# A change to a kernel

A Trainium2 kernel in raw Bass. Each change is traced through the code before it is run; then its result is given, and at the end why.

## The inputs

From the reference program:

~~~python
kernel_name = 'mk_flamingo_gated_d2_seqx_r8_4bec26'
~~~

The reference program's inputs, by name, type and shape:

~~~text
x: float32 [8, 128, 256]
ctx_2048: float32 [8, 128, 256]
g_xattn: float32 [2]
g_ffn: float32 [2]
L0_xattn_time_decay: float32 [256]
L0_xattn_time_first: float32 [256]
L0_ffn_w_gate: float32 [1024, 256]
L0_ffn_w_up: float32 [1024, 256]
L0_ffn_w_down: float32 [256, 1024]
L1_xattn_w: float32 [256]
L1_xattn_u: float32 [256]
L1_ffn_w_gate_up: float32 [1408, 256]
L1_ffn_w_down: float32 [256, 704]
~~~

## The kernel

This version passes the check below.

~~~python
import numpy as np
import concourse.bass as bass
from concourse import mybir
from contextlib import ExitStack
def flamingo_gated_kernel(nc, x_in, ctx_t, chan, eye, w0, w1_gu, w1_dn, scales, out):
    f32, f16, bf16 = mybir.dt.float32, mybir.dt.float16, mybir.dt.bfloat16
    ALU, ACT, AX = mybir.AluOpType, mybir.ActivationFunctionType, mybir.AxisListType
    B, T, C = x_in.shape
    NCH = C // 128
    TP = T + 1
    W2 = NCH * TP
    HID0 = w0.shape[2] // NCH
    NJ0 = HID0 // 128
    PH = w1_gu.shape[0]
    NJ1 = w1_gu.shape[2]
    HID1 = PH * NJ1
    HALF0, HALF1 = HID0 // 2, HID1 // 2
    ROUND = float(3 * 2 ** 22)
    MAGIC = ROUND + 0x6600
    OFF = -1536.0
    QMAX = 127.0
    LN_EPS = 1e-5
    RMS_EPS = 1e-6
    MIN0 = 1e-5
    MIN1 = 1e-8
    L = B
    ctx = ExitStack()
    with ctx:
        def sb(name, shape, dt=f32):
            return ctx.enter_context(nc.sbuf_tensor(name, shape, dt))
        def pb(name, shape, dt=f32):
            return ctx.enter_context(nc.psum_tensor(name, shape, dt))
        def sem(name):
            return ctx.enter_context(nc.semaphore(name))
        X = sb("X", [128, B, C])
        V = sb("V", [128, B, NCH, TP])
        CH = sb("CH", [128, 12])
        I32 = sb("I32", [128, 128])
        I16 = sb("I16", [128, 128], f16)
        ones = sb("ones", [128, 2 * T])
        minus_half = sb("minus_half", [128, 1])
        minus_one = sb("minus_one", [128, 1])
        magic = sb("magic", [128, 1])
        unround = sb("unround", [128, 1])
        W0 = sb("W0", [128, 3, NCH * HID0])
        W0q = sb("W0q", [128, 3, NCH * HID0], bf16)
        W1 = sb("W1", [PH, 2, NJ1, C])
        W1m = sb("W1m", [PH, 2, 2, C])
        W1q = sb("W1q", [128, NCH * 2, PH, NJ1], bf16)
        D1 = sb("D1", [128, NCH, HID1])
        D1m = sb("D1m", [128, NCH, HID1])
        D1q = sb("D1q", [PH, NJ1, C], bf16)
        S1 = sb("S1", [PH, 2 * NJ1])
        R1 = sb("R1", [PH, 2 * NJ1])
        SD = sb("SD", [128, NCH])
        RD = sb("RD", [128, NCH])
        S1b = sb("S1b", [128, 4, HALF1])
        SDb = sb("SDb", [128, C])
        wexp = sb("wexp", [128, NCH])
        dec = sb("dec", [128, 2, NCH])
        UAB = sb("UAB", [128, 2, 2, NCH])
        AB = sb("AB", [128, 2, 2, 2, NCH])
        DIA = sb("DIA", [128, 2, 2, 2, NCH, 128])
        gate = sb("gate", [128, 4])
        DEC = sb("DEC", [128, 2, 2, NCH, TP])
        wabs = sb("wabs", [128, 6])
        wsum = sb("wsum", [128, 3])
        wmean = sb("wmean", [128, 3])
        wscale = sb("wscale", [128, 3])
        wworth = sb("wworth", [128, 6])
        absdump = sb("absdump", [128, HID0])
        ST6 = sb("ST6", [128, 2, 6])
        MV = sb("MV", [128, 2, 2])
        VE = sb("VE", [128, 2, 1])
        RSTD = sb("RSTD", [128, 2, 1])
        K = sb("K", [128, 2, C])
        EG = sb("EG", [128, 2, 2, NCH * TP])
        SC = sb("SC", [128, 2, 2, NCH * TP])
        LN = sb("LN", [128, 2, C])
        R0 = sb("R0", [128, 2, C])
        NR = sb("NR", [128, 2, 2, C])
        Y = sb("Y", [128, 2, C])
        FST6 = sb("FST6", [128, 2, 6])
        FMV = sb("FMV", [128, 2, 2])
        XC = sb("XC", [128, 2, C])
        AX1 = sb("AX1", [128, 2, 1])
        RX1 = sb("RX1", [128, 2, 1])
        QS1 = sb("QS1", [128, 2, 1])
        P1 = sb("P1", [128, 2, 8])
        P2 = sb("P2", [128, 2, 8])
        QX = sb("QX", [128, 2, C])
        XQ = sb("XQ", [128, 2, C], bf16)
        GS = sb("GS", [128, 2, HALF1])
        US = sb("US", [128, 2, HALF1])
        SIL = sb("SIL", [128, 2, HALF0])
        H = sb("H", [128, 2, HID0])
        SQ = sb("SQ", [128, HID0])
        SS = sb("SS", [128, 2, 1])
        AX2 = sb("AX2", [128, 2, 1])
        RX2 = sb("RX2", [128, 2, 1])
        QS2 = sb("QS2", [128, 2, 1])
        HM = sb("HM", [128, 2, HID0])
        HQ = sb("HQ", [128, 2, NJ0, 128], bf16)
        OS = sb("OS", [128, 2, C])
        pP = [pb(f"pP{h}", [128, 2, 512]) for h in range(2)]
        pT = pb("pT", [128, 512])
        pO = pb("pO", [128, 512])
        pH32 = pb("pH32", [128, 2, C])
        pW = pb("pW", [128, 2, C])
        pH = pH32[:, :, :].rearrange("p k c -> p (k c)").bitcast(f16).rearrange("p (j n) -> p j n", j=NJ0)
        pT16 = pT[:, :].bitcast(f16)
        pK = [pT, pO]
        pND = [pH32, pW]
        pB = [pP[h][:, 0, :].bitcast(f16) for h in range(2)]
        pD = [pP[h][:, 1, :].bitcast(f16) for h in range(2)]
        s_chan, s_eye, s_x0, s_xr, s_v, s_vr, s_w1, s_d1, s_out = map(sem, (
            "chan_loaded", "eye_loaded", "x_first_loaded", "x_rest_loaded", "v_first_loaded", "v_rest_loaded",
            "w1_loaded", "d1_loaded", "out_stored"))
        s_w0 = [sem(f"w0_loaded_{name}") for name in ("gate", "up", "down")]
        s_pads, s_cst, s_ones, s_u, s_wexp, s_d, s_dec, s_gate, s_ab, s_gab, s_dia, s_i16, s_magic = map(sem, (
            "pads_set", "pool_constants", "ones_set", "u_split", "w_exp", "decay_exp", "decay_tiles", "gates_tanh",
            "ab_exp", "ab_gated", "ab_diagonals", "eye16_ready", "magic_set"))
        s_abs, s_wsum, s_wtot, s_wmean, s_wscale, s_wworth, s_wA, s_w0q = map(sem, (
            "w0_abs", "w0_partial", "w0_total", "w0_mean", "w0_scale", "w0_worth", "w0_rounded",
            "w0_ternary"))
        s_wB = sem("w0_down_rounded")
        s_amx, s_scl, s_rcp, s_sout, s_sin = map(sem, (
            "w1_rowmax", "w1_rowscale", "w1_recip", "scales_stored", "scales_loaded"))
        s_w1m, s_w1t, s_w1q, s_d1m, s_d1t, s_d1q = map(sem, (
            "w1_rounded", "w1_transposed", "w1_quantised", "d1_rounded", "d1_transposed", "d1_quantised"))
        s_bn, s_mv, s_ve, s_rstd, s_k, s_kT, s_exp, s_ev, s_scan, s_nd, s_ln, s_r0, s_nr, s_y = map(sem, (
            "bn_done", "meanvar_ready", "var_eps", "rstd_ready", "k_ready", "kT_ready", "exp_ready", "ev_ready",
            "scan_done", "numden_ready", "ln_den", "recip_guess", "newton_residue", "y_ready"))
        s_xw = [sem(f"x_updated_wkv{layer}") for layer in range(2)]
        s_xf = [sem(f"x_updated_ffn{layer}") for layer in range(2)]
        s_fbn, s_fmv, s_xc, s_ax1, s_rx1, s_qs1, s_qx, s_xT, s_xq, s_mm, s_gs, s_sil, s_us, s_h = map(sem, (
            "ffn_bn_done", "ffn_meanvar", "x_centred", "x_absmax", "x_recip_absmax", "x_quant_scale", "x_rounded",
            "x_transposed", "x_quantised", "gateup_ready", "gate_scaled", "silu_ready", "up_scaled", "h_ready"))
        s_ax2, s_rx2, s_qs2, s_sq, s_hma, s_hmb, s_hT, s_hq, s_dn, s_os = map(sem, (
            "h_absmax", "h_recip_absmax", "h_quant_scale", "h_sumsq", "h_rounded_act", "h_rounded_pool",
            "h_transposed", "h_quantised", "down_ready", "down_scaled"))
        s_var, s_rg, s_m1, s_unit, s_usq, s_ms, s_hr, s_rg2, s_m2, s_deq = map(sem, (
            "x_var_eps", "x_rstd_over_guard", "x_magnitude", "x_unit", "x_unit_squared", "h_mean_square", "h_rrms",
            "h_unit_over_guard", "h_magnitude", "down_unit"))
        s_pausev, s_pausep = sem("vector_pauses"), sem("pool_pauses")
        block = ctx.enter_context(nc.Block())
        EDGE = 3
        def phases(eng, steps):
            for k, step in enumerate(steps):
                for i in range(EDGE):
                    if k:
                        steps[k - 1](L + i, L + i)
                    step(i, i)
                step(EDGE, EDGE)
                with eng.Fori(EDGE + 1, L - 1, 2) as s:
                    step(s, 4)
                    step(s + 1, 5)
            for i in range(EDGE):
                steps[-1](L + i, L + i)
        def has(m, lag):
            return 0 <= m - lag < L
        @block.sync
        def _(sp):
            xv = x_in.rearrange("b t c -> t b c")
            sp.dma_start(CH[:, :], chan).then_inc(s_chan, 16)
            sp.dma_start(X[:, 0:2, :], xv[:, 0:2, :]).then_inc(s_x0, 16)
            sp.dma_start(I32[:, :], eye).then_inc(s_eye, 16)
            sp.dma_start(V[:, 0:2, :, :], ctx_t[:, 0:2, :, :]).then_inc(s_v, 16)
            sp.dma_start(X[:, 2:B, :], xv[:, 2:B, :]).then_inc(s_xr, 16)
            sp.dma_start(V[:, 2:B, :, :], ctx_t[:, 2:B, :, :]).then_inc(s_vr, 16)
            for w in range(3):
                sp.dma_start(W0[:, w, :], w0[:, w, :]).then_inc(s_w0[w], 16)
            sp.dma_start(W1[:, :, :, :], w1_gu).then_inc(s_w1, 16)
            sp.dma_start(D1[:, :, :], w1_dn).then_inc(s_d1, 16)
            ng = 2 * HID1
            sp.wait_ge(s_scl, 2)
            sp.dma_start(scales[0:ng].rearrange("(h p j) -> p h j", h=2, j=NJ1),
                         S1[:, :].rearrange("p (h j) -> p h j", h=2)).then_inc(s_sout, 16)
            sp.dma_start(scales[ng:ng + C].rearrange("(p c) -> p c", c=NCH), SD[:, :]).then_inc(s_sout, 16)
            sp.wait_ge(s_sout, 32)
            sp.dma_start(S1b[:, :, :].rearrange("p q n -> p (q n)"),
                         scales[None, 0:ng].to_broadcast([128, ng])).then_inc(s_sin, 16)
            sp.dma_start(SDb[:, :], scales[None, ng:ng + C].to_broadcast([128, C])).then_inc(s_sin, 16)
            for b in range(B):
                sp.wait_ge(s_xf[1], b + 1)
                sp.dma_start(out[b, :, :], X[:, b, :]).then_inc(s_out, 16)
            sp.wait_ge(s_out, 16 * B)
        @block.gpsimd
        def _(pool):
            g = nc.gpsimd
            g.memset(EG[:, :, :, :], 1.0).then_inc(s_pads, 1)
            g.memset(minus_half[:, :], -0.5)
            g.memset(minus_one[:, :], -1.0)
            g.memset(DEC[:, :, :, :, :], 0.0).then_inc(s_cst, 1)
            pool.wait_ge(s_cst, 1)
            def wkv(layer):
                def step(s, m):
                    if has(m, 0):
                        p, t = m % 2, s + layer * L
                        done = t + 1
                        pool.wait_ge(s_mv, done)
                        pool.sem_inc(s_pausep, 1)
                        g.tensor_scalar(VE[:, p, :], MV[:, p, 1:2], 1.0, LN_EPS, ALU.mult, ALU.add).then_inc(s_ve, 1)
                        pool.wait_ge(s_ve, done)
                        g.tensor_tensor(RSTD[:, p, :], VE[:, p, :], minus_half[:, :], ALU.pow).then_inc(s_rstd, 1)
                    if has(m, 1):
                        p, t = (m - 1) % 2, s - 1 + layer * L
                        if layer == 0 and m == 1:
                            pool.wait_ge(s_v, 16)
                        if layer == 0 and m == 3:
                            pool.wait_ge(s_vr, 16)
                        v = V[:, s - 1, :, :].rearrange("p c t -> p (c t)")
                        pool.wait_ge(s_exp, t + 1)
                        g.tensor_tensor(EG[:, p, 0, :], EG[:, p, 1, :], v, ALU.mult).then_inc(s_ev, 1)
                    if has(m, 3):
                        p, t = (m - 3) % 2, s - 3 + layer * L
                        pool.wait_ge(s_y, t + 1)
                        g.tensor_tensor(X[:, s - 3, :], X[:, s - 3, :], Y[:, p, :], ALU.add).then_inc(s_xw[layer], 1)
                return step
            def ffn(layer):
                G = MIN0 if layer == 0 else MIN1 * QMAX
                def down_unit(s, m):
                    if has(m, 2):
                        p, t = (m - 2) % 2, s - 2 + layer * L
                        q = P2[:, p, :]
                        rg2 = q[:, 2:3] if layer == 0 else P1[:, p, 6:7]
                        pool.wait_ge(s_ax2, t + 1)
                        if layer == 0:
                            pool.wait_ge(s_rg2, t + 1)
                        else:
                            pool.wait_ge(s_unit, t + 1)
                        pool.sem_inc(s_pausep, 1)
                        g.tensor_scalar(q[:, 3:4], AX2[:, p, :], rg2, 1.0, ALU.mult, ALU.max).then_inc(s_m2, 1)
                        pool.wait_ge(s_m2, t + 1)
                        g.tensor_tensor(q[:, 4:5], q[:, 3:4], wworth[:, 2 + layer:3 + layer], ALU.mult).then_inc(s_deq, 1)
                def step(s, m):
                    if layer == 0 and m == 0:
                        pool.wait_ge(s_wworth, 1)
                    if has(m, 2) and layer == 0:
                        p, t = (m - 2) % 2, s - 2
                        q = P2[:, p, :]
                        pool.wait_ge(s_sq, t + 1)
                        pool.wait_ge(s_usq, t + 1)
                        pool.sem_inc(s_pausep, 1)
                        g.tensor_scalar(q[:, 0:1], SS[:, p, :], P1[:, p, 7:8], RMS_EPS * G * G, ALU.mult,
                                        ALU.add).then_inc(s_ms, 1)
                        pool.wait_ge(s_ms, t + 1)
                        g.tensor_tensor(q[:, 1:2], q[:, 0:1], minus_half[:, :], ALU.pow).then_inc(s_hr, 1)
                        pool.wait_ge(s_hr, t + 1)
                        g.tensor_tensor(q[:, 2:3], q[:, 1:2], P1[:, p, 6:7], ALU.mult).then_inc(s_rg2, 1)
                    if layer == 1:
                        down_unit(s, m)
                    if has(m, 0):
                        p, t = m % 2, s + layer * L
                        q = P1[:, p, :]
                        mul, add = (1.0 + RMS_EPS, RMS_EPS * LN_EPS) if layer == 0 else (1.0, LN_EPS)
                        pool.wait_ge(s_fmv, t + 1)
                        pool.sem_inc(s_pausep, 1)
                        g.tensor_scalar(q[:, 0:1], FMV[:, p, 1:2], mul * G * G, add * G * G, ALU.mult,
                                        ALU.add).then_inc(s_var, 1)
                        pool.wait_ge(s_var, t + 1)
                        g.tensor_tensor(q[:, 1:2], q[:, 0:1], minus_half[:, :], ALU.pow).then_inc(s_rg, 1)
                    if has(m, 2) and layer == 0:
                        p, t = (m - 2) % 2, s - 2
                        pool.wait_ge(s_qs2, t + 1)
                        pool.sem_inc(s_pausep, 1)
                        g.tensor_scalar(HM[:, p, HALF0:HID0], H[:, p, HALF0:HID0], QS2[:, p, :], MAGIC, ALU.mult,
                                        ALU.add).then_inc(s_hmb, 1)
                    if has(m, 1) and layer == 1:
                        p, t = (m - 1) % 2, s - 1 + L
                        for h in range(2):
                            pool.wait_ge(s_sil, 2 * t + h + 1)
                            pool.wait_ge(s_us, 2 * (s - 1) + h + 1)
                            pool.wait_ge(s_hT, t - 1)
                            g.tensor_tensor(H[:, p, h * HALF1:(h + 1) * HALF1], SIL[:, h, 0:HALF1], US[:, h, :],
                                            ALU.mult).then_inc(s_h, 1)
                    if layer == 0:
                        down_unit(s, m)
                    if has(m, 0):
                        p, t = m % 2, s + layer * L
                        q = P1[:, p, :]
                        pool.wait_ge(s_ax1, t + 1)
                        pool.wait_ge(s_rg, t + 1)
                        pool.sem_inc(s_pausep, 1)
                        g.tensor_scalar(q[:, 2:3], AX1[:, p, :], q[:, 1:2], 1.0, ALU.mult, ALU.max).then_inc(s_m1, 1)
                        pool.wait_ge(s_m1, t + 1)
                        if layer == 0:
                            g.tensor_tensor(q[:, 5:6], q[:, 2:3], wworth[:, 0:1], ALU.mult)
                            g.tensor_tensor(q[:, 6:7], q[:, 2:3], wworth[:, 1:2], ALU.mult).then_inc(s_unit, 1)
                            pool.wait_ge(s_unit, t + 1)
                            pool.sem_inc(s_pausep, 1)
                            g.tensor_scalar(q[:, 7:8], q[:, 6:7], q[:, 6:7], G * G / HID0, ALU.mult, ALU.mult).then_inc(s_usq, 1)
                        else:
                            g.tensor_tensor(q[:, 5:6], q[:, 2:3], wworth[:, 4:5], ALU.mult)
                            g.tensor_tensor(q[:, 6:7], q[:, 2:3], wworth[:, 5:6], ALU.mult).then_inc(s_unit, 1)
                return step
            def with_weights(step):
                def both(s, m):
                    step(s, m)
                    if m == 0:
                        pool.wait_ge(s_wscale, 1)
                        pool.sem_inc(s_pausep, 1)
                        g.tensor_scalar(W0[:, 2, :], W0[:, 2, :], wscale[:, 2:3], ROUND, ALU.mult,
                                        ALU.add).then_inc(s_wB, 1)
                return both
            def with_d1(step):
                def both(s, m):
                    step(s, m)
                    if m == 1:
                        pool.wait_ge(s_rcp, 2)
                        pool.wait_ge(s_d1, 16)
                        for c in range(NCH):
                            g.tensor_scalar(D1m[:, c, :], D1[:, c, :], RD[:, c:c + 1], MAGIC, ALU.mult,
                                            ALU.add).then_inc(s_d1m, 1)
                return both
            phases(pool, [wkv(0), with_weights(ffn(0)), with_d1(wkv(1)), ffn(1)])
        @block.scalar
        def _(act):
            a = nc.scalar
            act.wait_ge(s_chan, 16)
            a.activation(wexp[:, :], CH[:, 0:2], ACT.Exp).then_inc(s_wexp, 1)
            act.wait_ge(s_wexp, 1)
            a.activation(dec[:, 0, :], wexp[:, :], ACT.Exp, scale=-1.0)
            a.activation(dec[:, 1, :], CH[:, 4:6], ACT.Exp).then_inc(s_d, 1)
            a.activation(gate[:, 0:2], CH[:, 8:10], ACT.Tanh, scale=-1.0)
            a.activation(gate[:, 2:4], CH[:, 10:12], ACT.Tanh).then_inc(s_gate, 1)
            act.wait_ge(s_u, 1)
            a.activation(AB[:, :, 0, :, :], UAB[:, :, :, :], ACT.Exp).then_inc(s_ab, 1)
            def wkv(layer, weights):
                def step(s, m):
                    if m == 0:
                        a.preload_act_table_set("natural_log_exp_and_others")
                    if m == 1:
                        act.wait_ge(s_pads, 1)
                    if has(m, 1):
                        p, t = (m - 1) % 2, s - 1 + layer * L
                        act.wait_ge(s_kT, t + 1)
                        a.activation(EG[:, p, 1, :].rearrange("p (c t) -> p c t", c=NCH)[:, :, 1:TP],
                                     pK[p][:, 0:C].rearrange("p (c t) -> p c t", c=NCH), ACT.Exp).then_inc(s_exp, 1)
                    weights(s, m)
                    if has(m, 2):
                        p, t = (m - 2) % 2, s - 2 + layer * L
                        act.wait_ge(s_nd, t + 1)
                        a.activation(LN[:, p, :], pND[p][:, 1, :], ACT.Ln).then_inc(s_ln, 1)
                        act.wait_ge(s_ln, t + 1)
                        a.activation(R0[:, p, :], LN[:, p, :], ACT.Exp, scale=-1.0).then_inc(s_r0, 1)
                return step
            def abs_piece(s, m):
                if 3 <= m < 9:
                    if m == 3:
                        act.wait_ge(s_w0[0], 16)
                        act.wait_ge(s_w0[1], 16)
                    if m == 5:
                        act.wait_ge(s_w0[2], 16)
                    w = W0[:, :, :].rearrange("p m n -> p (m n)")
                    a.activation(absdump[:, :], w[:, bass.ds((s - 3) * HID0, HID0)], ACT.Abs,
                                 accum_out=wabs[:, bass.ds(s - 3, 1)]).then_inc(s_abs, 1)
            def w1_block(s, m):
                if has(m, 1):
                    p = (m - 1) % 2
                    act.wait_ge(s_w1t, s)
                    src = pB[p][:, 0:4 * PH].rearrange("q (a n) -> q a n", a=4)
                    a.activation(W1q[:, :, :, bass.ds(s - 1, 1)].rearrange("q a n j -> q a (n j)"), src, ACT.Copy,
                                 bias=OFF).then_inc(s_w1q, 1)
                if m == 3:
                    for c in range(NCH):
                        act.wait_ge(s_d1t, c + 1)
                        a.activation(D1q[:, :, c:C:NCH], pD[c][0:PH, :].rearrange("q (j n) -> q j n", j=NJ1),
                                     ACT.Copy, bias=OFF).then_inc(s_d1q, 1)
                if has(m, 0):
                    p = m % 2
                    if m == 0:
                        act.wait_ge(s_rcp, 1)
                        act.wait_ge(s_magic, 1)
                    for h in range(2):
                        last = a.activation(W1m[:, p, h, :], W1[:, h, s, :], ACT.Identity,
                                            scale=R1[:, bass.ds(s + h * NJ1, 1)], bias=magic[0:PH, :])
                    last.then_inc(s_w1m, 1)
            def ffn(layer):
                half = HALF0 if layer == 0 else HALF1
                def silu(s, m, h):
                    if has(m, 1):
                        p, t = (m - 1) % 2, s - 1 + layer * L
                        act.wait_ge(s_unit, t + 1)
                        if layer == 0:
                            act.wait_ge(s_mm, 2 * t + h + 1)
                            src = pP[h][:, 0, 0:half]
                        else:
                            act.wait_ge(s_gs, 2 * (s - 1) + h + 1)
                            src = GS[:, h, :]
                        a.activation(SIL[:, h, 0:half], src, ACT.Silu, scale=P1[:, p, 5:6]).then_inc(s_sil, 1)
                def h_round(s, m):
                    if has(m, 2):
                        p, t = (m - 2) % 2, s - 2 + layer * L
                        n = HALF0 if layer == 0 else HID1
                        act.wait_ge(s_qs2, t + 1)
                        a.activation(HM[:, p, 0:n], H[:, p, 0:n], ACT.Copy, scale=QS2[:, p, :], bias=MAGIC).then_inc(s_hma, 1)
                def x_round(s, m):
                    if has(m, 0):
                        p, t = m % 2, s + layer * L
                        act.wait_ge(s_qs1, t + 1)
                        a.activation(QX[:, p, :], XC[:, p, :], ACT.Copy, scale=QS1[:, p, :], bias=MAGIC).then_inc(s_qx, 1)
                def h_evacuate(s, m):
                    if has(m, 2):
                        p, t = (m - 2) % 2, s - 2 + layer * L
                        k = 128 if layer == 0 else PH
                        act.wait_ge(s_hT, t + 1)
                        a.activation(HQ[0:k, p, :, :], pH[0:k, :, :], ACT.Copy, bias=OFF).then_inc(s_hq, 1)
                def h_squares(s, m):
                    if has(m, 1) and layer == 0:
                        p, t = (m - 1) % 2, s - 1
                        act.wait_ge(s_h, 2 * t + 2)
                        a.activation(SQ[:, :], H[:, p, :], ACT.Square, accum_out=SS[:, p, :]).then_inc(s_sq, 1)
                def step(s, m):
                    if layer == 1:
                        h_round(s, m)
                    silu(s, m, 0)
                    silu(s, m, 1)
                    if layer == 0:
                        h_round(s, m)
                    x_round(s, m)
                    h_evacuate(s, m)
                    h_squares(s, m)
                return step
            def w0_sign(w):
                if w < 2:
                    act.wait_ge(s_wA, w + 1)
                else:
                    act.wait_ge(s_wB, 1)
                a.activation(W0q[:, w, :], W0[:, w, :], ACT.Sign, bias=unround[:, :]).then_inc(s_w0q, 1)
            def with_w0(step):
                def both(s, m):
                    if m == 0:
                        w0_sign(0)
                    step(s, m)
                    if m == 0:
                        w0_sign(1)
                    if m == 1:
                        w0_sign(2)
                return both
            phases(act, [wkv(0, abs_piece), with_w0(ffn(0)), wkv(1, w1_block), ffn(1)])
        @block.vector
        def _(dve):
            v = nc.vector
            v.memset(ones[:, :], 1.0).then_inc(s_ones, 1)
            v.memset(unround[:, :], -ROUND)
            v.memset(magic[:, :], MAGIC).then_inc(s_magic, 1)
            dve.wait_ge(s_chan, 16)
            u = CH[:, 0:8].rearrange("p (l k c) -> p l k c", l=2, k=2)[:, :, 1, :]
            v.tensor_scalar(UAB[:, :, 0, :], u, 0.0, -1.0, ALU.max, ALU.mult)
            v.tensor_scalar(UAB[:, :, 1, :], u, 0.0, None, ALU.min).then_inc(s_u, 1)
            def wkv(layer):
                def step(s, m):
                    if has(m, 1):
                        p, t = (m - 1) % 2, s - 1 + layer * L
                        dve.wait_ge(s_rstd, t + 1)
                        v.tensor_scalar(K[:, p, :], X[:, s - 1, :], MV[:, p, 0:1], RSTD[:, p, :], ALU.subtract,
                                        ALU.mult).then_inc(s_k, 1)
                    if has(m, 0):
                        p, t = m % 2, s + layer * L
                        if layer == 0:
                            if m == 0:
                                dve.wait_ge(s_x0, 16)
                            if m == 2:
                                dve.wait_ge(s_xr, 16)
                        else:
                            dve.wait_ge(s_xf[0], s + 1)
                        v.bn_stats(ST6[:, p, :], X[:, s, :]).then_inc(s_bn, 1)
                    if has(m, 2):
                        p, t = (m - 2) % 2, s - 2 + layer * L
                        dve.wait_ge(s_ev, t + 1)
                        if m == 2:
                            dve.wait_ge(s_dec, layer + 1)
                        v.tensor_tensor_scan(out=SC[:, p, :, :].rearrange("p k n -> p (k n)"),
                                             data0=DEC[:, layer, :, :, :].rearrange("p k c t -> p (k c t)"),
                                             data1=EG[:, p, :, :].rearrange("p k n -> p (k n)"),
                                             initial=0.0, op0=ALU.mult, op1=ALU.add).then_inc(s_scan, 1)
                    if has(m, 0):
                        p, t = m % 2, s + layer * L
                        dve.wait_ge(s_bn, t + 1)
                        dve.sem_inc(s_pausev, 1)
                        v.bn_aggr(MV[:, p, :], ST6[:, p, :]).then_inc(s_mv, 1)
                        if layer == 0 and m == 0:
                            consts()
                    if has(m, 3):
                        p, t = (m - 3) % 2, s - 3 + layer * L
                        dve.wait_ge(s_r0, t + 1)
                        v.tensor_tensor(NR[:, p, :, :], pND[p][:, :, :], R0[:, p, None, :].to_broadcast([128, 2, C]),
                                        ALU.mult).then_inc(s_nr, 1)
                    if has(m, 3):
                        p, t = (m - 3) % 2, s - 3 + layer * L
                        dve.wait_ge(s_nr, t + 1)
                        v.scalar_tensor_tensor(out=Y[:, p, :], in0=NR[:, p, 1, :], scalar=-2.0, in1=NR[:, p, 0, :],
                                               op0=ALU.add, op1=ALU.mult).then_inc(s_y, 1)
                    if layer == 0 and m == 2:
                        constants(1)
                return step
            def constants(layer):
                for c in range(NCH):
                    last = v.tensor_scalar(DEC[:, layer, :, c, 2:TP],
                                           ones[:, 0:2 * (TP - 2)].rearrange("p (k t) -> p k t", k=2),
                                           dec[:, layer, c:c + 1], None, ALU.mult)
                last.then_inc(s_dec, 1)
                for kind in range(2):
                    for term in range(2):
                        for c in range(NCH):
                            last = v.tensor_scalar(DIA[:, layer, kind, term, c, :], I32[:, :],
                                                   AB[:, layer, kind, term, c:c + 1], None, ALU.mult)
                last.then_inc(s_dia, 1)
            def consts():
                dve.wait_ge(s_gate, 1)
                dve.wait_ge(s_ab, 1)
                for layer in range(2):
                    last = v.tensor_scalar(AB[:, layer, 1, :, :], AB[:, layer, 0, :, :], gate[:, layer:layer + 1],
                                           None, ALU.mult)
                last.then_inc(s_gab, 1)
                dve.wait_ge(s_ones, 1)
                dve.wait_ge(s_cst, 1)
                dve.wait_ge(s_d, 1)
                dve.wait_ge(s_eye, 16)
                v.tensor_copy(I16[:, :], I32[:, :]).then_inc(s_i16, 1)
                dve.wait_ge(s_gab, 1)
                constants(0)
            def ffn(layer):
                half = HALF0 if layer == 0 else HALF1
                def stats(s, m):
                    if has(m, 0):
                        p, t = m % 2, s + layer * L
                        dve.wait_ge(s_xw[layer], s + 1)
                        v.bn_stats(FST6[:, p, :], X[:, s, :]).then_inc(s_fbn, 1)
                def meanvar(s, m):
                    if has(m, 0):
                        p, t = m % 2, s + layer * L
                        dve.wait_ge(s_fbn, t + 1)
                        dve.sem_inc(s_pausev, 1)
                        v.bn_aggr(FMV[:, p, :], FST6[:, p, :]).then_inc(s_fmv, 1)
                def centre(s, m):
                    if has(m, 0):
                        p, t = m % 2, s + layer * L
                        dve.wait_ge(s_fmv, t + 1)
                        v.tensor_scalar(XC[:, p, :], X[:, s, :], FMV[:, p, 0:1], None, ALU.subtract).then_inc(s_xc, 1)
                def x_absmax(s, m):
                    if has(m, 0):
                        p, t = m % 2, s + layer * L
                        dve.wait_ge(s_xc, t + 1)
                        v.tensor_reduce(AX1[:, p, :], XC[:, p, :], AX.X, ALU.max,
                                        apply_absolute_value=True).then_inc(s_ax1, 1)
                def x_recip(s, m):
                    if has(m, 0):
                        p, t = m % 2, s + layer * L
                        dve.wait_ge(s_ax1, t + 1)
                        v.reciprocal(RX1[:, p, :], AX1[:, p, :]).then_inc(s_rx1, 1)
                def x_scale(s, m):
                    if has(m, 0):
                        p, t = m % 2, s + layer * L
                        dve.wait_ge(s_rg, t + 1)
                        dve.wait_ge(s_rx1, t + 1)
                        v.tensor_scalar(QS1[:, p, :], RX1[:, p, :], P1[:, p, 1:2], QMAX, ALU.min, ALU.mult).then_inc(s_qs1, 1)
                def x_evacuate(s, m):
                    if has(m, 1):
                        p, t = (m - 1) % 2, s - 1 + layer * L
                        dve.wait_ge(s_xT, t + 1)
                        v.tensor_scalar(XQ[:, p, :], pT16[:, 0:C], OFF, None, ALU.add).then_inc(s_xq, 1)
                def gate_scaled(s, m, h):
                    if has(m, 1):
                        p, t = (m - 1) % 2, s - 1 + L
                        if m == 1 and h == 0:
                            dve.wait_ge(s_sin, 32)
                        dve.wait_ge(s_mm, 2 * t + h + 1)
                        v.tensor_tensor(GS[:, h, :], pP[h][:, 0, 0:half], S1b[:, h, :], ALU.mult).then_inc(s_gs, 1)
                def up_scaled(s, m, h):
                    if has(m, 1):
                        v.tensor_tensor(US[:, h, :], pP[h][:, 1, 0:half], S1b[:, 2 + h, :], ALU.mult).then_inc(s_us, 1)
                def product(s, m, h):
                    if has(m, 1):
                        p, t = (m - 1) % 2, s - 1
                        if m >= 3:
                            dve.wait_ge(s_hT, t - 1)
                        dve.wait_ge(s_mm, 2 * t + h + 1)
                        dve.wait_ge(s_sil, 2 * t + h + 1)
                        v.tensor_tensor(H[:, p, h * half:(h + 1) * half], SIL[:, h, 0:half], pP[h][:, 1, 0:half],
                                        ALU.mult).then_inc(s_h, 1)
                def h_absmax(s, m):
                    if has(m, 2):
                        p, t = (m - 2) % 2, s - 2 + layer * L
                        dve.wait_ge(s_h, 2 * t + 2)
                        v.tensor_reduce(AX2[:, p, :], H[:, p, 0:2 * half], AX.X, ALU.max,
                                        apply_absolute_value=True).then_inc(s_ax2, 1)
                def h_recip(s, m):
                    if has(m, 2):
                        p, t = (m - 2) % 2, s - 2 + layer * L
                        dve.wait_ge(s_ax2, t + 1)
                        v.reciprocal(RX2[:, p, :], AX2[:, p, :]).then_inc(s_rx2, 1)
                def h_scale(s, m):
                    if has(m, 2):
                        p, t = (m - 2) % 2, s - 2 + layer * L
                        dve.wait_ge(s_rg2 if layer == 0 else s_unit, t + 1)
                        dve.wait_ge(s_rx2, t + 1)
                        rg2 = P2[:, p, 2:3] if layer == 0 else P1[:, p, 6:7]
                        v.tensor_scalar(QS2[:, p, :], RX2[:, p, :], rg2, QMAX, ALU.min, ALU.mult).then_inc(s_qs2, 1)
                def down_scaled(s, m):
                    if has(m, 3) and layer == 1:
                        p, t = (m - 3) % 2, s - 3 + L
                        dve.wait_ge(s_dn, t + 1)
                        v.tensor_tensor(OS[:, p, :], pO[:, 0:C], SDb[:, :], ALU.mult).then_inc(s_os, 1)
                def residual(s, m):
                    if has(m, 3):
                        p, t = (m - 3) % 2, s - 3 + layer * L
                        dve.wait_ge(s_deq, t + 1)
                        if layer == 0:
                            dve.wait_ge(s_dn, t + 1)
                        else:
                            dve.wait_ge(s_os, s - 3 + 1)
                        o = pO[:, 0:C] if layer == 0 else OS[:, p, :]
                        v.scalar_tensor_tensor(out=X[:, s - 3, :], in0=o, scalar=P2[:, p, 4:5], in1=X[:, s - 3, :],
                                               op0=ALU.mult, op1=ALU.add).then_inc(s_xf[layer], 1)
                def step(s, m):
                    stats(s, m)
                    x_evacuate(s, m)
                    h_absmax(s, m)
                    meanvar(s, m)
                    h_recip(s, m)
                    centre(s, m)
                    if layer == 0:
                        x_absmax(s, m)
                        product(s, m, 0)
                        h_scale(s, m)
                        x_recip(s, m)
                        x_scale(s, m)
                        product(s, m, 1)
                    else:
                        h_scale(s, m)
                        x_absmax(s, m)
                        gate_scaled(s, m, 0)
                        x_recip(s, m)
                        up_scaled(s, m, 0)
                        x_scale(s, m)
                        gate_scaled(s, m, 1)
                        up_scaled(s, m, 1)
                        down_scaled(s, m)
                    residual(s, m)
                return step
            def w1_rowmax(s, m):
                if has(m, 1):
                    if m == 1:
                        dve.wait_ge(s_w1, 16)
                    rows = S1[:, :].rearrange("p (h j) -> p h j", h=2)
                    v.tensor_reduce(rows[:, :, bass.ds(s - 1, 1)], W1[:, :, bass.ds(s - 1, 1), :], AX.X, ALU.max,
                                    apply_absolute_value=True).then_inc(s_amx, 1)
            def w1_scales():
                dve.wait_ge(s_amx, NJ1)
                v.tensor_scalar(S1[:, :], S1[:, :], 1.0 / QMAX, MIN1, ALU.mult, ALU.max).then_inc(s_scl, 1)
                dve.wait_ge(s_scl, 1)
                v.reciprocal(R1[:, :], S1[:, :]).then_inc(s_rcp, 1)
            def d1_scales():
                dve.wait_ge(s_d1, 16)
                v.tensor_reduce(SD[:, :], D1[:, :, :], AX.X, ALU.max, apply_absolute_value=True).then_inc(s_amx, 1)
                dve.wait_ge(s_amx, NJ1 + 1)
                v.tensor_scalar(SD[:, :], SD[:, :], 1.0 / QMAX, MIN1, ALU.mult, ALU.max).then_inc(s_scl, 1)
                dve.wait_ge(s_scl, 2)
                v.reciprocal(RD[:, :], SD[:, :]).then_inc(s_rcp, 1)
            def w0_means():
                dve.wait_ge(s_abs, 6)
                pairs = wabs[:, :].rearrange("p (m a) -> p m a", a=2)
                v.tensor_tensor(wsum[:, :], pairs[:, :, 0], pairs[:, :, 1], ALU.add).then_inc(s_wsum, 1)
                dve.wait_ge(s_wtot, 1)
                v.tensor_scalar(wmean[:, :], pP[0][:, 0, 0:3], 1.0 / (HID0 * C), 1e-5, ALU.mult, ALU.max).then_inc(s_wmean, 1)
                dve.wait_ge(s_wmean, 1)
                v.reciprocal(wscale[:, :], wmean[:, :]).then_inc(s_wscale, 1)
                v.tensor_scalar(wworth[:, 0:2], wmean[:, 0:2], MIN0 / QMAX, None, ALU.mult)
                v.tensor_scalar(wworth[:, 2:3], wmean[:, 2:3], gate[:, 2:3], MIN0 / QMAX, ALU.mult, ALU.mult)
                v.tensor_scalar(wworth[:, 3:4], gate[:, 3:4], MIN1, None, ALU.mult)
                v.memset(wworth[:, 4:5], MIN1)
                v.memset(wworth[:, 5:6], 1.0 / QMAX).then_inc(s_wworth, 1)
                dve.wait_ge(s_wscale, 1)
            def w0_round(w):
                v.tensor_scalar(W0[:, w, :], W0[:, w, :], wscale[:, w:w + 1], ROUND, ALU.mult, ALU.add).then_inc(s_wA, 1)
            def with_weights(step):
                def both(s, m):
                    if m == 0:
                        w0_means()
                        w0_round(0)
                        w0_round(1)
                    step(s, m)
                return both
            def with_scales(step):
                def both(s, m):
                    step(s, m)
                    w1_rowmax(s, m)
                    if m == L:
                        w1_scales()
                    if m == L + 1:
                        d1_scales()
                return both
            phases(dve, [wkv(0), with_scales(with_weights(ffn(0))), wkv(1), ffn(1)])
        @block.tensor
        def _(pe):
            n = nc.tensor
            pe.wait_ge(s_eye, 16)
            pe.wait_ge(s_i16, 1)
            def wkv(layer, weights):
                def step(s, m):
                    if has(m, 1):
                        p, t = (m - 1) % 2, s - 1 + layer * L
                        if layer == 1 and m == 2:
                            pe.wait_ge(s_xf[0], L)
                        pe.wait_ge(s_k, t + 1)
                        for c in range(NCH):
                            last = n.transpose(pK[p][:, c * 128:(c + 1) * 128], K[:, p, c * 128:(c + 1) * 128], I32[:, :])
                        last.then_inc(s_kT, 1)
                    if has(m, 2):
                        p, t = (m - 2) % 2, s - 2 + layer * L
                        if m == 2:
                            pe.wait_ge(s_dia, layer + 1)
                        pe.wait_ge(s_scan, t + 1)
                        for kind in (1, 0):
                            for c in range(NCH):
                                o = pND[p][:, kind, c * 128:(c + 1) * 128]
                                n.matmul(o, SC[:, p, kind, c * TP:c * TP + T], DIA[:, layer, 1 - kind, 0, c, :],
                                         start=True, stop=False)
                                last = n.matmul(o, EG[:, p, kind, c * TP + 1:(c + 1) * TP],
                                                DIA[:, layer, 1 - kind, 1, c, :], start=False, stop=True)
                        last.then_inc(s_nd, 1)
                    weights(s, m)
                return step
            def w1_block(s, m):
                if has(m, 0):
                    p = m % 2
                    if m == 0:
                        pe.wait_ge(s_h, 2 * L)
                    if m >= 2:
                        pe.wait_ge(s_w1q, s - 1)
                    pe.wait_ge(s_w1m, s + 1)
                    low = W1m[:, p, :, :].rearrange("p h c -> p (h c)").bitcast(f16)
                    for c in range(NCH):
                        for h in range(2):
                            o = (c * 2 + h) * PH
                            i = 2 * (h * C + c * 128)
                            last = n.transpose(pB[p][:, o:o + PH], low[:, i:i + 256:2], I16[0:PH, 0:PH])
                    last.then_inc(s_w1t, 1)
                if m == 2:
                    for c in range(NCH):
                        pe.wait_ge(s_d1m, c + 1)
                        low = D1m[:, c, :].bitcast(f16)
                        for j in range(NJ1):
                            last = n.transpose(pD[c][0:PH, j * 128:(j + 1) * 128], low[:, 2 * j * PH:2 * (j + 1) * PH:2],
                                               I16[:, :])
                        last.then_inc(s_d1t, 1)
            def ffn(layer):
                half = HALF0 if layer == 0 else HALF1
                nj, k = (NJ0, 128) if layer == 0 else (NJ1, PH)
                def weight(kind, c, h):
                    if layer == 0:
                        o = c * HID0 + h * half
                        return W0q[:, kind, o:o + half]
                    w = W1q[:, c * 2 + kind, :, :].rearrange("p n j -> p (n j)")
                    return w[:, h * half:(h + 1) * half]
                def down(j):
                    return W0q[:, 2, j * C:(j + 1) * C] if layer == 0 else D1q[:, j, :]
                def step(s, m):
                    if has(m, 1):
                        p, t = (m - 1) % 2, s - 1 + layer * L
                        if layer == 0 and m == 1:
                            pe.wait_ge(s_w0q, 2)
                            pe.wait_ge(s_wmean, 1)
                        if layer == 1 and m == 1:
                            pe.wait_ge(s_w1q, NJ1)
                            pe.wait_ge(s_d1q, NCH)
                        pe.wait_ge(s_xq, t + 1)
                        for h in range(2):
                            if m > 1:
                                pe.wait_ge(s_h, 2 * t + h - 1)
                            for kind in range(2):
                                for c in range(NCH):
                                    last = n.matmul(pP[h][:, kind, 0:half], XQ[:, p, c * 128:(c + 1) * 128],
                                                    weight(kind, c, h), start=c == 0, stop=c == NCH - 1)
                            last.then_inc(s_mm, 1)
                    if has(m, 3):
                        p, t = (m - 3) % 2, s - 3 + layer * L
                        pe.wait_ge(s_hq, t + 1)
                        if m > 3:
                            pe.wait_ge(s_xf[layer], s - 3)
                        if layer == 0 and m == 3:
                            pe.wait_ge(s_w0q, 3)
                        for j in range(nj):
                            last = n.matmul(pO[:, 0:C], HQ[0:k, p, j, :], down(j), start=j == 0, stop=j == nj - 1)
                        last.then_inc(s_dn, 1)
                    if has(m, 2):
                        p, t = (m - 2) % 2, s - 2 + layer * L
                        pe.wait_ge(s_hma, t + 1)
                        low = HM[:, p, :].bitcast(f16)
                        for j in range(nj):
                            if layer == 0 and j == nj // 2:
                                pe.wait_ge(s_hmb, t + 1)
                            last = n.transpose(pH[0:k, j, :], low[:, 2 * j * k:2 * (j + 1) * k:2], I16[:, :])
                        last.then_inc(s_hT, 1)
                    if has(m, 0):
                        p, t = m % 2, s + layer * L
                        pe.wait_ge(s_qx, t + 1)
                        low = QX[:, p, :].bitcast(f16)
                        for c in range(NCH):
                            last = n.transpose(pT16[:, c * 128:(c + 1) * 128], low[:, c * 256:(c + 1) * 256:2], I16[:, :])
                        last.then_inc(s_xT, 1)
                return step
            def with_w0(step):
                def both(s, m):
                    if m == 0:
                        pe.wait_ge(s_wsum, 1)
                        n.matmul(pP[0][:, 0, 0:3], ones[:, 0:128], wsum[:, :], start=True, stop=True).then_inc(s_wtot, 1)
                    step(s, m)
                return both
            phases(pe, [wkv(0, lambda s, m: None), with_w0(ffn(0)), wkv(1, w1_block), ffn(1)])
def kernel(**inputs):
    import concourse.bacc as bacc
    from concourse.bass_utils import run_bass_kernel_spmd
    a = {k: np.asarray(v) for k, v in inputs.items()}
    def chunks(v):
        return v.reshape(2, 128).T
    gates = np.concatenate([a["g_xattn"], a["g_ffn"]])
    hid0 = a["L0_ffn_w_gate"].shape[0]
    hid1 = a["L1_ffn_w_down"].shape[1]
    blocks1 = 8
    batch, tokens, width = a["x"].shape
    ctx = a["ctx_2048"].transpose(2, 0, 1).reshape(2, 128, batch, tokens).transpose(1, 2, 0, 3)
    data = {
        "x_in": a["x"],
        "ctx_t": np.concatenate([ctx[:, :, :, :1], ctx], axis=3),
        "chan": np.concatenate([chunks(a["L0_xattn_time_decay"]), chunks(a["L0_xattn_time_first"]),
                                chunks(a["L1_xattn_w"]), chunks(a["L1_xattn_u"]),
                                np.broadcast_to(gates, (128, 4))], axis=1),
        "eye": np.eye(128, dtype=np.float32),
        "w0": np.stack([a["L0_ffn_w_gate"].T.reshape(2, 128, hid0).transpose(1, 0, 2).reshape(128, -1),
                        a["L0_ffn_w_up"].T.reshape(2, 128, hid0).transpose(1, 0, 2).reshape(128, -1),
                        a["L0_ffn_w_down"].T.reshape(hid0 // 128, 128, 256).transpose(1, 0, 2).reshape(128, -1)], axis=1),
        "w1_gu": a["L1_ffn_w_gate_up"].reshape(2, hid1 // blocks1, blocks1, 256).transpose(1, 0, 2, 3),
        "w1_dn": a["L1_ffn_w_down"].reshape(128, 2, hid1),
    }
    data = {k: np.ascontiguousarray(v) for k, v in data.items()}
    nc = bacc.Bacc("TRN2", target_bir_lowering=False, num_devices=1)
    args = [nc.dram_tensor(k, v.shape, mybir.dt.from_np(v.dtype), kind="ExternalInput").ap() for k, v in data.items()]
    out = nc.dram_tensor("out", a["x"].shape, mybir.dt.float32, kind="ExternalOutput").ap()
    scales = nc.dram_tensor("scales", (2 * hid1 + width,), mybir.dt.float32, kind="Internal").ap()
    flamingo_gated_kernel(nc, *args, scales, out)
    r = run_bass_kernel_spmd(nc, [data], core_ids=[0])
    return r.results[0]["out"]
~~~

## The check

Each version is built for the chip and then run in the instruction-level simulator with its race detector on. The run must end, and the outputs must be finite and agree with the reference within bounds. A version can fail by a data race, a semaphore race, a deadlock, NaN or inf, wrong values, a read of memory that it has not written, or a refusal by the build. The simulator fills memory that was never written with NaN and refuses most reads of bytes that still belong to an earlier tile.

## Change 1, to the kernel above

~~~diff
--- before.py
+++ after.py
@@ -109,10 +109,10 @@
         pW = pb("pW", [128, 2, C])
         pH = pH32[:, :, :].rearrange("p k c -> p (k c)").bitcast(f16).rearrange("p (j n) -> p j n", j=NJ0)
         pT16 = pT[:, :].bitcast(f16)
-        pK = [pT, pO]
+        pK = [pT, pP[1][:, 1, :]]
         pND = [pH32, pW]
         pB = [pP[h][:, 0, :].bitcast(f16) for h in range(2)]
-        pD = [pP[h][:, 1, :].bitcast(f16) for h in range(2)]
+        pD = pP[0][:, 1, :].bitcast(f16)
         s_chan, s_eye, s_x0, s_xr, s_v, s_vr, s_w1, s_d1, s_out = map(sem, (
             "chan_loaded", "eye_loaded", "x_first_loaded", "x_rest_loaded", "v_first_loaded", "v_rest_loaded",
             "w1_loaded", "d1_loaded", "out_stored"))
@@ -148,9 +148,13 @@
         def phases(eng, steps):
             for k, step in enumerate(steps):
                 for i in range(EDGE):
+                    new_first = k == 2 and i > 0
+                    if new_first:
+                        step(i, i)
                     if k:
                         steps[k - 1](L + i, L + i)
-                    step(i, i)
+                    if not new_first:
+                        step(i, i)
                 step(EDGE, EDGE)
                 with eng.Fori(EDGE + 1, L - 1, 2) as s:
                     step(s, 4)
@@ -306,7 +310,7 @@
             def with_d1(step):
                 def both(s, m):
                     step(s, m)
-                    if m == 1:
+                    if m == 2:
                         pool.wait_ge(s_rcp, 2)
                         pool.wait_ge(s_d1, 16)
                         for c in range(NCH):
@@ -328,7 +332,7 @@
             a.activation(AB[:, :, 0, :, :], UAB[:, :, :, :], ACT.Exp).then_inc(s_ab, 1)
             def wkv(layer, weights):
                 def step(s, m):
-                    if m == 0:
+                    if m == layer:
                         a.preload_act_table_set("natural_log_exp_and_others")
                     if m == 1:
                         act.wait_ge(s_pads, 1)
@@ -362,11 +366,6 @@
                     src = pB[p][:, 0:4 * PH].rearrange("q (a n) -> q a n", a=4)
                     a.activation(W1q[:, :, :, bass.ds(s - 1, 1)].rearrange("q a n j -> q a (n j)"), src, ACT.Copy,
                                  bias=OFF).then_inc(s_w1q, 1)
-                if m == 3:
-                    for c in range(NCH):
-                        act.wait_ge(s_d1t, c + 1)
-                        a.activation(D1q[:, :, c:C:NCH], pD[c][0:PH, :].rearrange("q (j n) -> q j n", j=NJ1),
-                                     ACT.Copy, bias=OFF).then_inc(s_d1q, 1)
                 if has(m, 0):
                     p = m % 2
                     if m == 0:
@@ -376,6 +375,11 @@
                         last = a.activation(W1m[:, p, h, :], W1[:, h, s, :], ACT.Identity,
                                             scale=R1[:, bass.ds(s + h * NJ1, 1)], bias=magic[0:PH, :])
                     last.then_inc(s_w1m, 1)
+                if m == 3:
+                    for c in range(NCH):
+                        act.wait_ge(s_d1t, c + 1)
+                        a.activation(D1q[:, :, c:C:NCH], pD[0:PH, :].rearrange("q (j n) -> q j n", j=NJ1),
+                                     ACT.Copy, bias=OFF).then_inc(s_d1q, 1)
             def ffn(layer):
                 half = HALF0 if layer == 0 else HALF1
                 def silu(s, m, h):
@@ -702,8 +706,6 @@
                 def step(s, m):
                     if has(m, 1):
                         p, t = (m - 1) % 2, s - 1 + layer * L
-                        if layer == 1 and m == 2:
-                            pe.wait_ge(s_xf[0], L)
                         pe.wait_ge(s_k, t + 1)
                         for c in range(NCH):
                             last = n.transpose(pK[p][:, c * 128:(c + 1) * 128], K[:, p, c * 128:(c + 1) * 128], I32[:, :])
@@ -738,12 +740,14 @@
                             i = 2 * (h * C + c * 128)
                             last = n.transpose(pB[p][:, o:o + PH], low[:, i:i + 256:2], I16[0:PH, 0:PH])
                     last.then_inc(s_w1t, 1)
-                if m == 2:
+                if m == 3:
                     for c in range(NCH):
                         pe.wait_ge(s_d1m, c + 1)
+                        if c:
+                            pe.wait_ge(s_d1q, c)
                         low = D1m[:, c, :].bitcast(f16)
                         for j in range(NJ1):
-                            last = n.transpose(pD[c][0:PH, j * 128:(j + 1) * 128], low[:, 2 * j * PH:2 * (j + 1) * PH:2],
+                            last = n.transpose(pD[0:PH, j * 128:(j + 1) * 128], low[:, 2 * j * PH:2 * (j + 1) * PH:2],
                                                I16[:, :])
                         last.then_inc(s_d1t, 1)
             def ffn(layer):
~~~

### Trace

1. The hunks in order.
 - `pK = [pT, pP[1][:, 1, :]]`: odd K transposes move from bank pO to the second bank of pP[1]. `pD` becomes one view of pP[0]'s second bank.
 - `phases`: for k == 2 (the hand-over ffn(0) to wkv(1)) and i = 1, 2, `step(i, i)` now precedes `steps[1](L + i, L + i)`, on all engines.
 - Pool `with_d1`: D1m work moves from m 1 to m 2.
 - ACT: the table preload moves to `m == layer`.
 - ACT `w1_block`: the D1q evacuation moves behind the W1m rounding and reads the single `pD`.
 - PE wkv: `pe.wait_ge(s_xf[0], L)` at layer 1, m 2, is removed.
 - PE `w1_block`: D1 transposes move from m 2 to m 3, with a new wait on `s_d1q`.

2. Operand legality. `pP[1][:, 1, :]` is [128, 512] fp32, one bank. `pK[p][:, 0:C]` takes 256 columns. `pD` bitcast to f16 has 1024 columns, and NJ1 = 8 blocks of 128 fill it exactly. The total PSUM is unchanged at eight banks: 2 + 2 + 1 + 1 + 1 + 1. Legal.

3. Does the new pK[1] collide with ffn(0) at the wkv(0) hand-over? The last odd K, tile L-1, is transposed in wkv0(L). PE wkv0(L+1) waits `s_scan` ≥ L, which waits `s_ev` and therefore `s_exp` = L. ffn0(1), the first writer of pP[1][:, 1], follows on PE. Closed. The same chain, on layer 1 counts, covers wkv(1) to ffn(1). The early `s_wtot` matmul touches pP[0]'s first bank only.

4. Does it collide with the reads of `product` at the second hand-over? The PE order is now ffn0(L), wkv1(0), wkv1(1), ffn0(L+1), wkv1(2), ffn0(L+2). In wkv1(0), `pe.wait_ge(s_h, 2 * L)` covers the last `product` read of pP[1][:, 1]. The first odd transpose is in wkv1(2), later on the queue. Within the loop, tile 3 is transposed in step 4, after step 3 waited `s_scan` for tile 1, which implies its exp. Closed.

5. The removed wait on `s_xf[0]` ordered pO between `residual` and the K transposes. pO is no longer in pK, so that purpose lapses. pT: K(0) in wkv1(1) follows ffn0(L), where PE waited `s_xq` ≥ L. Closed.

6. D1 and deadlock. In PE step 3, after `s_w1q` ≥ 2 and `s_w1m` ≥ 4, W1 transposes run, then `s_d1m` ≥ 1, D1 transposes, `s_d1t` = 1, then a wait for `s_d1q` ≥ 1. ACT step 3 waits `s_w1t` ≥ 3 (PE step 2), writes W1m so `s_w1m` = 4, and only then waits `s_d1t`. The move of the D1q block lets PE proceed. Pool's D1m work at m 2 needs `s_rcp` ≥ 2 from DVE ffn0(L+1), which precedes DVE wkv1(2). The second transpose batch waits `s_d1q` ≥ 1, protecting the shared bank. Closed.

7. Reorder and deadlock. wkv1(1) needs X tile 1 (`s_xf[0]` ≥ 2), wkv1(2) tile 2; the residuals of tiles 1 and 2 come at m = 4 and 5, or by L+1 if L is 4, before use. wkv1(1) on PE needs K(0), and on ACT kT(0); none needs ffn0(L+1). wkv1(2) needs nothing from ffn0(L+2). No cycle.

8. Table preload at m 1 in layer 1: ACT's wkv1(0) has no Exp, and ffn0(L+1) uses only Copy. Harmless.

9. Which other bank is shared between the two swapped phases? `pND = [pH32, pW]`, and `pH` is a view of pH32. In ffn0(L+1), PE does the hT transposes of tile L-1 into pH, then `s_hT` = L. ACT, in ffn0(L+1), waits that and reads: `a.activation(HQ[0:k, p, :, :], pH[0:k, :, :], ACT.Copy, bias=OFF).then_inc(s_hq, 1)`, giving `s_hq` = L. In wkv1(2), `has(m, 2)` with tile 0 gives p = 0, so PE matmuls with `start=True` write pND[0] = pH32.

10. What ordered these before? ffn0(L+2) on PE has `has(m, 3)` with t = L-1: `pe.wait_ge(s_hq, t + 1)`, that is `s_hq` ≥ L. It used to stand before wkv1(2). It now stands after it. In ffn0(L+1) the wait is only `s_hq` ≥ L-1, and it precedes the hT transposes.

11. Could another wait imply `s_hq` = L before the matmul? PE in wkv1(2) waits `s_k` ≥ L+2, `s_dia` ≥ 2 and `s_scan` ≥ L+1.
 - `s_k` L+2: DVE K(1) waits `s_rstd` L+2, from Pool wkv1(1), from DVE's bn_aggr in wkv1(1). No ACT evacuation.
 - `s_scan` L+1: DVE waits `s_ev` L+1, Pool waits `s_exp` L+1, ACT's exp of tile 0 in wkv1(1), which now runs before ACT's ffn0(L+1).
 - DVE ffn0(L+1) sits before K(1): `h_absmax` and `h_scale` of L-1, and `residual` of L-2. The residual needs `s_dn` ≥ L-1, whose PE matmul used `s_hq` L-1. Nothing there depends on `s_hq` L.
 - The wait on `s_w1m` ≥ 3, which ACT raises after the evacuation, is in `weights(s, m)`, after the nd matmuls. PE wkv1(1)'s `s_w1m` ≥ 2 comes from ACT before the evacuation.
 No path exists.

12. Size of the overlap: PE finishes hT, then transposes K(1) and, with scan(0) ready, begins the nd matmuls on the whole of bank pH32 while ACT may still be reading it. The Trainium skill (PSUM page) says engines run unsynchronised on one bank × quadrant without arbitration and that a TensorE write against a ScalarE read collides. In-order PE issue gives no order against ACT.

13. Odd tile: nd(1) goes to pW in step 3, after ffn0(L+2), and pW has no ffn use. Tile 2 to pH32 in step 4 comes after the `s_hq` ≥ L wait. Only tile 0 is exposed.

14. Forecast: one fault, an unordered write of pH32 by wkv1(2)'s matmuls against ACT's `h_evacuate` of tile L-1, opened by moving wkv1(2) before ffn0(L+2). The race detector should report it; wrong values would only be a later consequence on some schedules. The deadlock, D1 and pK questions close.

Verdict before the run: it fails with a data race (chance of passing: 6 in 100).

### Result

The version failed with a data race.

~~~text
PsumBankConflict: PSUM bank conflict (core 0): PE WRITE(pH32) and the earlier Activation READ(pH32) both use PSUM bank 6, partitions 0-31, and nothing orders them: the earlier instruction is Activation instruction #93 and engine PE is only synchronized with Activation instructions through #92.
Prior Instruction I-920 : ACT Activation wait:S[h_transposed]>=8 out=[dt.bfloat16@HQ_set+1024:[[2048, 128], [1, 1024]]] in=[dt.float16@pH32_set:[[1024, 128], [1, 1024]], -1536, 1, 0] func=ActivationFunctionType.Copy  update:S[h_quantised]++1
Current Instruction I-2313 :  PE Matmult wait:S[scan_done]>=9 out=[dt.float32@pH32_set+256:[[512, 128], [1, 128]]] in=[dt.float32@DIA_set+1024:[[2048, 128], [1, 128]], dt.float32@SC_set+258:[[1032, 128], [1, 128]]] start_tensor_calc=True stop_tensor_calc=False tile_size=(128, 128) tile_position=(0, 0) 
~~~

## Trying a fix

Steps 9 to 11 found this fault. I-920 is `h_evacuate` of tile L-1 (`h_transposed` >= 8), and I-2313 is `wkv(1)`'s first matmul of tile 0 (`scan_done` >= 9). PE knows Activation only through #92, so the matmuls need `s_hq` >= L before them.

~~~diff
--- before.py
+++ after.py
@@ -715,4 +715,6 @@
                         if m == 2:
                             pe.wait_ge(s_dia, layer + 1)
+                            if layer == 1:
+                                pe.wait_ge(s_hq, L)
                         pe.wait_ge(s_scan, t + 1)
                         for kind in (1, 0):
~~~

The wait covers the last read of `pH` before either kind writes `pND[0]`. ACT raises `s_hq` to L in `ffn0(L+1)`, which precedes `wkv1(2)` on ACT and on PE, and its `s_hT` comes from PE's earlier step, so no cycle forms. Later increments follow on ACT, so the count is safe. The remaining risk is a second conflict hidden behind this one, in the moved D1 work or the removed `s_xf[0]` wait; the recount of both finds none. Chance of passing: 91 in 100.

The patched version passed the check.

The run confirms that the added `pe.wait_ge(s_hq, L)` closes the race and blocks no engine, with the rest of change 1 in place; the patched version was not run on a chip. It cures the fault and keeps the swapped order. It rules out an overlap of tile 0's nd matmuls with the last layer 0 evacuation, which is the fault itself; K(1)'s transposes stay ahead of the wait. No hunk of the change was tested alone.

## Why change 1 failed

The message names what is missing, an order between the two accesses; the Trainium skill's PSUM page asks for one by bank × quadrant. Before the change several waits ordered them, among them the one in ffn0(L+2), which then stood ahead of wkv1(2), the deleted `pe.wait_ge(s_xf[0], L)`, through residual L-1 and its `s_dn`, and the wait for `s_scan` >= L+1, since ACT's exp of tile 0 then ran after the evacuation. Restoring the deleted wait would deadlock, since PE's down matmul for that residual now comes after wkv1(2).

On a chip, by that page, an overlap raises `PSUM_COLLISION` and the read gets mostly wrong data; whether the two would overlap in time is not run.

The trace in hindsight. The forecast was right. Steps 9 to 11 decided it: the bank shared through `pND`, the `s_hq` ≥ L wait now behind wkv1(2), and the search of the other waits. Step 5 is incomplete: it gives the removed `s_xf[0]` wait only its pO purpose, though that wait also implied `s_hq` = L. Step 10 is incomplete too: it names only one of the waits that ordered the two accesses before. The result confirms step 12's missing order, but not its overlap in time. That the D1 rework, the new `pK` and the moved table preload open no further fault is supported by the patched version, which keeps them all together with the reordered `phases`.

To carry over. When a change swaps the order of two pipeline phases, list the waits each phase carries for banks it shares with the other, also through views such as `pH` and `pND[0]`, and check that each still precedes the access it guarded or that another wait gives the order. Do the same for a wait removed because its named purpose has lapsed.
